# A change to a kernel

A Trainium2 kernel in Tile. Each change is traced through the code before it is run; then its result is given, and at the end why.

## The inputs

From the reference program:

~~~python
kernel_name = 'mk_prb_d2_jaxref_r4_c83c49'
~~~

The reference program's inputs, by name, type and shape:

~~~text
L0_attn_x: float32 [4, 2048, 256]
L0_attn_Wa: float32 [256, 256]
L0_attn_Wx: float32 [256, 256]
L0_attn_ba: float32 [256]
L0_attn_bx: float32 [256]
L0_attn_Lam: float32 [256]
L0_ffn_Wq: float32 [256, 1024]
L0_ffn_bq: float32 [1024]
L0_ffn_Wk: float32 [256, 1024]
L0_ffn_bk: float32 [1024]
L0_ffn_Wv: float32 [256, 1024]
L0_ffn_bv: float32 [1024]
L0_ffn_Wr: float32 [256, 16]
L0_ffn_br: float32 [16]
L0_ffn_Wo: float32 [256, 256]
L0_ffn_bo: float32 [256]
L1_attn_W_q: float32 [256, 256]
L1_attn_b_q: float32 [256]
L1_attn_W_k: float32 [256, 256]
L1_attn_b_k: float32 [256]
L1_attn_W_v: float32 [256, 256]
L1_attn_b_v: float32 [256]
L1_attn_W_o: float32 [256, 256]
L1_attn_b_o: float32 [256]
L1_ffn_W_r: float32 [256, 256]
L1_ffn_W_k: float32 [256, 256]
L1_ffn_W_v: float32 [256, 256]
L1_ffn_mu_r: float32 [256]
L1_ffn_mu_k: float32 [256]
~~~

## The kernel

This version passes the check below. Parts that the changes do not touch are left out, as marked.

~~~python
import math
from contextlib import ExitStack, contextmanager
import concourse.bass as bass
import concourse.tile as tile
from concourse import mybir
from concourse.masks import make_identity
from concourse._compat import with_exitstack
FP = mybir.dt.float32
BF = mybir.dt.bfloat16
U32 = mybir.dt.uint32
AF = mybir.ActivationFunctionType
ALU = mybir.AluOpType
AX = mybir.AxisListType
ENGINES = (mybir.EngineType.PE, mybir.EngineType.Activation, mybir.EngineType.DVE, mybir.EngineType.Pool)
P = 128
QB = 512
# ... lines 17 to 19 left out
def in_order(tc):
    traced = tc.nc.cur_bb.bb.instructions
    start = len(traced)
    yield
    last = {}
    for i in traced[start:]:
        if i.engine not in ENGINES:
            continue
        if i.engine in last:
            tc.add_manual_dep(i, last[i.engine].name,
                              mybir.DependencyInfo(mybir.DependencyClass.NoSync, mybir.DependencyReason.DATA),
                              reason="in_order")
        last[i.engine] = i
class Later:
    def __init__(self):
        self.waiting = []
    def put(self, slots, work):
        self.waiting.append([slots, work])
    def slot(self):
# ... lines 39 to 42 left out
        for _, work in due:
            work()
    def finish(self):
        while self.waiting:
            self.slot()
def steps(stream, count):
    for _ in range(count):
        if next(stream, StopIteration) is StopIteration:
            return False
    return True
@with_exitstack
def two_layers(ctx: ExitStack, tc: tile.TileContext, x, Wa, Wx, ba, bx, Lam,
               Wq, bq, Wk, bk, Wv, bv, Wr, br, Wo, bo,
               Wq1, bq1, Wk1, bk1, Wv1, bv1, Wo1, bo1,
               W_r, W_k, W_v, mu_r, mu_k, out):
    nc = tc.nc
    PE, ACT, DVE, POOL, SP = nc.tensor, nc.scalar, nc.vector, nc.gpsimd, nc.sync
    B, T, D = x.shape
    assert D == 2 * P and T % 1024 == 0
    NT = T // P
    NQ = T // QB
# ... lines 64 to 72 stand in the diff
    c1 = ctx.enter_context(tc.tile_pool(name="c1", bufs=2))
# ... lines 74 to 97 stand in the diff
        for q in range(NQ):
            SP.dma_start(rows_of(both, 4 * q, 4), src[:, 4 * q:4 * q + 4, :])
        return both
    def rows_of(both, n, count):
        n0 = n % (NT // 2)
        return both[n // (NT // 2)][:, n0:n0 + count, :]
    x_next = load_x(0)
    ident = const.tile([P, P], FP, tag="ident", name="ident")
    make_identity(nc, ident)
    mean_w = const.tile([P, P], FP, tag="mean_w", name="mean_w")
    POOL.memset(mean_w, 1.0 / T)
    ident_b = const.tile([P, P], BF, tag="ident_b", name="ident_b")
    DVE.tensor_copy(ident_b, ident)
    cmask = const.tile([P, P], BF, tag="cmask", name="cmask")
    POOL.memset(cmask, 0.0)
    POOL.affine_select(out=cmask, in_=cmask, compare_op=ALU.is_ge, fill=MASKED, base=0,
# ... lines 114 to 121 stand in the diff
        ACT.dma_start(t, w.rearrange("(c p) f -> p c f", p=P))
        return t
    def load_row(v, name):
        t = const.tile([P, v.shape[0]], FP, tag=name, name=name)
# ... lines 126 to 151 stand in the diff
    wr, br_b = load_w(Wr, "wr"), load_row(br, "br_b")
# ... lines 153 to 159 stand in the diff
        POOL.memset(t, 0.0)
        for c in range(2):
            POOL.tensor_copy(t[:, c, :].rearrange("p (h s) -> p h s", s=32)[:, :, 0:DH1],
# ... lines 163 to 169 stand in the diff
        t = const.tile([P, 2, D], FP, tag=name, name=name)
        ps = bank().rearrange("p (c d) -> p c d", c=2)
        for c in range(2):
            for d in range(2):
                PE.transpose(ps[:, c, d * P:(d + 1) * P], n[:, d, c * P:(c + 1) * P], ident)
# ... lines 175 to 227 stand in the diff
                    PE.transpose(ps[:, i * P:(i + 1) * P], y[:, q * QB + i * P:q * QB + (i + 1) * P], ident)
# ... lines 229 to 249 stand in the diff
        top = sm.tile([P, 8], FP, tag="top", name=f"top_{b}")
        idx = sm.tile([P, 8], U32, tag="idx", name=f"idx_{b}")
        DVE.max(top, dist)
# ... lines 253 to 315 stand in the diff
            for c in range(2):
                for i in range(2):
# ... lines 318 to 347 stand in the diff
                self.pT = half_tile(f"pT_{self.name}").rearrange("p (n q) -> p n q", q=P)
            for i in range(2):
                tr = bank()
                for n in range(4):
                    PE.transpose(tr[:, n * P:(n + 1) * P], self.p[j][:, i, n * P:(n + 1) * P], ident)
                n0 = 8 * i + 4 * j
                (DVE.tensor_copy if i == 0 else ACT.copy)(self.pT[:, n0:n0 + 4, :],
                                                          tr.rearrange("p (n q) -> p n q", q=P))
        def weigh(self):
            acc = bank()
            N = NT // 2
            for n in range(N):
                for i in range(2):
                    PE.matmul(acc[i * DH:(i + 1) * DH, 0:P], lhsT=self.v[i][:, n, self.k * DH:(self.k + 1) * DH],
                              rhs=self.pT[:, 8 * i + n, :], start=(n == 0), stop=(n == N - 1))
            self.o = c1.tile([P, P], FP, tag="o", name=f"o_{self.name}")
            ACT.copy(self.o, acc[:, 0:P])
            self.rc = sm.tile([P, 1], FP, tag="rc", name=f"rc_{self.name}")
            DVE.tensor_reduce(self.rc, self.sums, AX.X, ALU.add)
            DVE.reciprocal(self.rc, self.rc)
        def project(self):
            ps = bank()
# ... lines 370 to 398 stand in the diff
                second.weigh()
# ... lines 400 to 412 stand in the diff
        for q in range(NQ):
            blk = slice(q * QB, (q + 1) * QB)
            for w, bias, dst in ((wq1, bq1_c, qT), (wk1, bk1_c, kT)):
                ps = own_bank()
                for c in range(2):
                    PE.matmul(ps, lhsT=w[:, c, g * P:(g + 1) * P], rhs=xT[c][:, blk],
                              start=(c == 0), stop=(c == 1))
# ... lines 420 to 427 stand in the diff
                t = 2 * n + i
# ... lines 429 to 439 stand in the diff
            self.own = kc == q
            self.n = (t + 1) * P if self.own else QB
            self.qs = slice(q * QB + t * P, q * QB + (t + 1) * P)
            self.ks = slice(kc * QB, kc * QB + self.n)
            self.qT, self.kT, self.mx, self.s = qT, kT, mx[:, t, :, kc:kc + 1], [None] * 4
        def scores(self, h):
            self.s[h] = own_bank()
            PE.matmul(self.s[h][:, 0:self.n], lhsT=self.qT[strip(h), self.qs], rhs=self.kT[strip(h), self.ks],
                      start=True, stop=not self.own)
            if not self.own:
                self.reduce(h)
        def mask(self):
            for h in range(4):
                PE.matmul(self.s[h][:, self.n - P:self.n], lhsT=ident_b, rhs=cmask, start=False, stop=True)
            for h in range(4):
                self.reduce(h)
        def reduce(self, h):
            DVE.tensor_reduce(self.mx[:, h, :], self.s[h][:, 0:self.n], AX.X, ALU.max)
    class Weights:
        def __init__(self, q, t, g, qT, kT, vs, acc):
# ... lines 460 to 466 stand in the diff
            c0 = self.c0
            if self.p[h // 2] is None:
                self.p[h // 2] = pex.tile([P, 2, QB], FP, tag="p", name=f"p1_{h // 2}")
            p, s = self.p[h // 2], own_bank()
            PE.matmul(s[:, c0:QB], lhsT=self.kT[strip(h), self.ks],
                      rhs=self.qT[strip(h), self.q0 + c0:self.q0 + QB], start=True, stop=True)
            ACT.activation(p[:, h % 2, c0:QB], s[:, c0:QB], AF.Exp, scale=SC1)
            if self.own and h % 2 == 1:
                POOL.affine_select(out=p[:, :, c0:c0 + P], in_=p[:, :, c0:c0 + P], compare_op=ALU.is_ge,
                                   fill=0.0, base=0, pattern=[[0, 2], [1, P]], channel_multiplier=-1)
        def weigh(self, lo, hi):
# ... lines 478 to 494 stand in the diff
                for q in range(NQ):
                    mx = sm.tile([P, 4, 4, q + 1], FP, tag="mx1", name=f"mx1_{b}_{g}_{q}",
                                 padded_shape=[P, 4, 4, NQ])
                    for t in range(4):
                        for kc in range(q + 1):
                            yield Maxima(q, t, kc, *qk[g], mx)
                            if q == NQ - 1 and g + 1 < NG and (t * (q + 1) + kc) % 2 == 1:
                                later.put(1, lambda p=projecting[g + 1]: steps(p, 1))
                    turn_maxima(g, q, mx)
        def turn_maxima(g, q, mx):
            nm, qT = nms[q % 2], qk[g][0]
            DVE.tensor_reduce(nm.rearrange("p t (h s) -> p t h s", s=32)[:, :, :, DH1:DH1 + 1], mx,
                              AX.X, ALU.max, negate=True)
            def rest():
                ps = own_bank()
                for t in range(4):
                    PE.transpose(ps[:, t * P:(t + 1) * P], nm[:, t, :], ident)
                blk = slice(q * QB, (q + 1) * QB)
                DVE.tensor_tensor(qT[:, blk], ps, qT[:, blk], ALU.add)
            later.put(1, rest)
        def attending():
            for g in range(NG):
                for q in range(NQ):
                    for t in range(4 * q + 4):
                        yield g, q, Weights(q, t, g, *qk[g], vs, acc)
        def divide(g, q):
            o = c2_tile(f"o1_{b}_{g}_{q}")
            ACT.copy(o, acc)
            def rest():
                tp = own_bank()
                for t in range(4):
                    PE.transpose(tp[:, t * P:(t + 1) * P], o[:, t * P:(t + 1) * P], ident)
                tp = tp.rearrange("p (t h s) -> p t h s", h=4, s=32)
                rc = sm.tile([P, 4, 4, 1], FP, tag="rc1", name=f"rc1_{b}_{g}_{q}")
                DVE.reciprocal(rc, tp[:, :, :, DH1:DH1 + 1])
                to = rows_of(vals, 4 * q, 4)[:, :, g * 64:(g + 1) * 64]
# ... lines 531 to 538 stand in the diff
            g, q, unit = before
            if unit.last:
                divide(g, q)
        ms = maxima()
        valuing = values1(b, xT, vs)
        for _ in range(4 * NQ + 2):
            m = next(ms)
            for h in range(4):
                m.scores(h)
            if m.own:
                m.mask()
# ... lines 550 to 556 stand in the diff
                    for h in range(4):
                        m.scores(h)
                    m.mask()
                groups = ((), (2, 0, 3, 1))
            else:
                groups = ((2, 3), (0, 1))
            for half_, heads in enumerate(groups):
                for h in heads:
                    w.scores(h)
                    if m is not None and not m.own:
                        m.scores((h + 2) % 4)
                if before is not None:
                    lo, hi = (half_, half_ + 1) if not before[2].first else (0, 2 * half_)
                    before[2].weigh(lo * QB // 2, hi * QB // 2)
                    if half_ == 1:
# ... lines 572 to 585 stand in the diff
            m = c4_tile(f"{n}_{b}_{q}")
            lo = 1 if q == 0 else 0
            for c in range(2):
                if lo:
                    POOL.memset(m[:, c, 0:1], 0.0)
                DVE.tensor_scalar(m[:, c, lo:QB], xT[c][:, q * QB - 1 + lo:(q + 1) * QB - 1],
                                  om[:, c:c + 1], None, ALU.mult)
                DVE.scalar_tensor_tensor(m[:, c, :], xT[c][:, q * QB:(q + 1) * QB], mu[:, c:c + 1],
                                         m[:, c, :], ALU.mult, ALU.add)
            mixed.append(m)
            yield
        xr, xk = mixed
        ka = c4_tile(f"ka_{b}_{q}")
        for d in range(2):
            ps = own_bank()
            for c in range(2):
                PE.matmul(ps, lhsT=w_kT[:, c, d * P:(d + 1) * P], rhs=xk[:, c, :], start=(c == 0), stop=(c == 1))
            ACT.activation(ka[:, d, :], ps, AF.Relu)
            POOL.tensor_tensor(ka[:, d, :], ka[:, d, :], ka[:, d, :], ALU.mult)
            yield
        av = c4_tile(f"av_{b}_{q}")
        for c in range(2):
# ... lines 608 to 614 stand in the diff
            for i in range(2):
                t = 2 * u + i
                ts_ = slice(t * P, (t + 1) * P)
                o = slice(i * D, (i + 1) * D)
                for c in range(2):
                    PE.matmul(rr[:, o], lhsT=xr[:, c, ts_], rhs=w_rT[:, c, :], start=(c == 0), stop=(c == 1))
                for c in range(2):
                    PE.matmul(ar[:, o], lhsT=av[:, c, ts_], rhs=wo1[:, c, :], start=(c == 0), stop=(c == 1))
# ... lines 623 to 630 stand in the diff
            DVE.tensor_tensor(xs, ar, xs, ALU.add)
# ... lines 632 to 655 stand in the diff
        'L1_attn_W_q', 'L1_attn_b_q', 'L1_attn_W_k', 'L1_attn_b_k', 'L1_attn_W_v', 'L1_attn_b_v',
        'L1_attn_W_o', 'L1_attn_b_o',
        'L1_ffn_W_r', 'L1_ffn_W_k', 'L1_ffn_W_v', 'L1_ffn_mu_r', 'L1_ffn_mu_k']
def kernel(**inputs):
    import numpy as _np
    import concourse.bacc as _bacc
    import concourse.tile as _tile
    from concourse import mybir as _mybir
    from concourse.bass_utils import run_bass_kernel_spmd as _run
    nc = _bacc.Bacc("TRN2", target_bir_lowering=False, num_devices=1)
    arrays, args = {}, []
    for name in _INS:
        a = _np.ascontiguousarray(inputs[name])
        arrays[f"in_{name}_dram"] = a
        args.append(nc.dram_tensor(f"in_{name}_dram", a.shape, _mybir.dt.from_np(a.dtype), kind="ExternalInput").ap())
    shape = inputs['L0_attn_x'].shape
    args.append(nc.dram_tensor("out_0_dram", shape, _mybir.dt.float32, kind="ExternalOutput").ap())
# ... lines 673 to 676 left out
~~~

## The check

Each version is built for the chip and then run in the instruction-level simulator with its race detector on. The run must end, and the outputs must be finite and agree with the reference within bounds. A version can fail by a data race, a semaphore race, a deadlock, NaN or inf, wrong values, a read of memory that it has not written, or a refusal by the build. The simulator fills memory that was never written with NaN and refuses most reads of bytes that still belong to an earlier tile. Tile gives a tile its slot at its first write; tiles of one tag take their slots in the order in which the code first writes them, while other ready work may be reordered; a deadlock over slots is found when the kernel is built. The race detector takes semaphore waits and drains, with what follows from them, as order. Queue order serves between TensorE's matmuls and transposes, except in the row-tile case below; on another engine it does not order a compute instruction's write after an earlier compute instruction's read, whatever the distance. It also counts as data races, when nothing orders them, two engines on one PSUM bank and 32-partition quadrant, reads included; two matmuls from different row tiles of one tiling mode into one bank and quadrant; and two Pool instructions in which different Q7 cores both read or both write the same 16 partitions, the cores being counted from each operand's start partition. A wait on an engine's compute instruction covers its earlier compute instructions. Most reads of SBUF or PSUM bytes last written under another tensor's name are refused, padding included.

## Change 1, to the kernel above

~~~diff
--- before.py
+++ after.py
@@ -64,9 +64,10 @@
     NH, NA, DH = 16, 4, 64
     NG, DH1 = 4, 16
     SC0 = 1.0 / math.sqrt(DH)
+    LN8 = math.log(8.0)
     SC1 = 1.0 / math.sqrt(DH1)
     const = ctx.enter_context(tc.tile_pool(name="const", bufs=1))
-    half = ctx.enter_context(tc.tile_pool(name="half", bufs=14))
+    half = ctx.enter_context(tc.tile_pool(name="half", bufs=15))
     pex = ctx.enter_context(tc.tile_pool(name="pex", bufs=4))
     c4 = ctx.enter_context(tc.tile_pool(name="c4", bufs=4))
     c2 = ctx.enter_context(tc.tile_pool(name="c2", bufs=2))
@@ -74,24 +75,20 @@
     hw = ctx.enter_context(tc.tile_pool(name="hw", bufs=NA))
     sm = ctx.enter_context(tc.tile_pool(name="sm", bufs=2))
     psum = ctx.enter_context(tc.tile_pool(name="psum", bufs=1, space=bass.MemoryType.PSUM))
-    pairs = [psum.tile([P, 2, QB], FP, tag=f"ps{i}", name=f"ps{i}") for i in range(4)]
-    banks = [pairs[i // 2][:, i % 2, :] for i in range(8)]
+    banks = [psum.tile([P, QB], FP, tag=f"bank{i}", name=f"bank{i}") for i in range(8)]
     def half_tile(name):
         return half.tile([P, T], FP, tag="half", name=name)
     def c4_tile(name):
         return c4.tile([P, 2, QB], FP, tag="c4", name=name)
     def c2_tile(name):
         return c2.tile([P, QB], FP, tag="c2", name=name)
-    turn = {"pair": 0, "bank": 0, "own": 0}
-    def score_pair():
-        turn["pair"] = (turn["pair"] + 1) % 2
-        return pairs[turn["pair"]]
+    turn = {"high": 0, "seven": 0}
     def bank():
-        turn["bank"] = (turn["bank"] + 1) % 4
-        return banks[4 + turn["bank"]]
+        turn["high"] = (turn["high"] + 1) % 4
+        return banks[4 + turn["high"]]
     def own_bank():
-        turn["own"] = (turn["own"] + 1) % 7
-        return banks[turn["own"]]
+        turn["seven"] = (turn["seven"] + 1) % 7
+        return banks[turn["seven"]]
     def load_x(b):
         src = x[b].rearrange("(n p) d -> p n d", p=P)
         both = [half_tile(f"x_{b}_{i}").rearrange("p (n d) -> p n d", d=D) for i in range(2)]
@@ -114,8 +111,12 @@
                        pattern=[[-1, P]], channel_multiplier=1)
     eps_c = const.tile([P, 1], FP, tag="eps", name="eps_c")
     POOL.memset(eps_c, EPS)
-    one_c = const.tile([P, 1], FP, tag="one", name="one_c")
-    POOL.memset(one_c, 1.0)
+    quarter_c = const.tile([P, 1], FP, tag="quarter", name="quarter_c")
+    POOL.memset(quarter_c, 0.25)
+    heads_row = const.tile([P, NH], FP, tag="heads_row", name="heads_row")
+    POOL.iota(heads_row, pattern=[[1, NH]], base=0, channel_multiplier=0,
+              allow_small_or_imprecise_dtypes=True)
+    DVE.memset(banks[7], 0.0)
     def load_w(w, name, pool=None, tag=None):
         cols = w.shape[1]
         t = (pool or const).tile([P, 2, cols], FP, tag=tag or name, name=name)
@@ -126,26 +127,37 @@
         ACT.dma_start(t, v.partition_broadcast(P))
         return t
     wa, wx = load_w(Wa, "wa"), load_w(Wx, "wx")
-    rows = c4.tile([14, P], FP, tag="c4", name="rows")
+    rows = c4.tile([18, P], FP, tag="c4", name="rows")
     POOL.memset(rows, 0.0)
-    for i, v in enumerate((ba, bx, Lam, mu_r, mu_k)):
+    for i, v in enumerate((ba, bx, Lam, mu_r, mu_k, bo, bv1)):
         ACT.dma_start(rows[2 * i:2 * i + 2, :], v.rearrange("(c p) -> c p", p=P))
-    ACT.dma_start(rows[10:14, :].rearrange("g (j s) -> g j s", s=32)[:, :, 0:DH1],
+    ACT.dma_start(rows[14:18, :].rearrange("g (j s) -> g j s", s=32)[:, :, 0:DH1],
                   bq1.rearrange("(g j d) -> g j d", j=4, d=DH1))
     rowk = c4.tile([NG, P], FP, tag="c4", name="rowk")
     POOL.memset(rowk, 0.0)
     POOL.memset(rowk.rearrange("g (j s) -> g j s", s=32)[:, :, DH1:DH1 + 1], 1.0)
     ACT.dma_start(rowk.rearrange("g (j s) -> g j s", s=32)[:, :, 0:DH1],
                   bk1.rearrange("(g j d) -> g j d", j=4, d=DH1))
-    cols = const.tile([P, 18], FP, tag="cols", name="cols")
+    rowb = c4.tile([3 * NH, P], FP, tag="c4", name="rowb")
+    for i, v in enumerate((bq, bk, bv)):
+        for j in range(2):
+            ACT.dma_start(rowb[i * NH:(i + 1) * NH, j * DH:(j + 1) * DH], v.rearrange("(h d) -> h d", d=DH))
+    cols = const.tile([P, 22 + 3 * NH], FP, tag="cols", name="cols")
     pv = bank()
-    PE.transpose(pv[:, 0:14], rows, ident[:14, :14])
-    PE.transpose(pv[:, 14:18], rowk, ident[:NG, :NG])
-    DVE.tensor_copy(cols, pv[:, 0:18])
-    ba_c, bx_c, mu_rc, mu_kc = cols[:, 0:2], cols[:, 2:4], cols[:, 6:8], cols[:, 8:10]
-    bq1_c, bk1_c = cols[:, 10:14], cols[:, 14:18]
+    PE.transpose(pv[:, 0:18], rows, ident[:18, :18])
+    PE.transpose(pv[:, 18:22], rowk, ident[:NG, :NG])
+    PE.transpose(pv[:, 22:22 + 3 * NH], rowb, ident[:3 * NH, :3 * NH])
+    DVE.tensor_copy(cols, pv[:, 0:22 + 3 * NH])
+    mu_rc, mu_kc, bo_c, bv1_c = cols[:, 6:8], cols[:, 8:10], cols[:, 10:12], cols[:, 12:14]
+    bq1_c, bk1_c = cols[:, 14:18], cols[:, 18:22]
+    head_biases = cols[:, 22:22 + 3 * NH].rearrange("p (v h) -> p v h", h=NH)
+    half_b = const.tile([P, 4], FP, tag="half_b", name="half_b")
+    DVE.tensor_scalar(half_b, cols[:, 0:4], 0.5, None, ALU.mult)
+    ba_c, bx_c = half_b[:, 0:2], half_b[:, 2:4]
     a_c = const.tile([P, 2], FP, tag="a_c", name="a_c")
     ACT.activation(a_c, cols[:, 4:6], AF.Sigmoid)
+    ACT.activation(a_c, a_c, AF.Ln)
+    DVE.tensor_scalar(a_c, a_c, -0.5 * LN8, None, ALU.add)
     omm = const.tile([P, 4], FP, tag="omm", name="omm")
     DVE.tensor_scalar(omm, cols[:, 6:10], -1.0, 1.0, ALU.mult, ALU.add)
     omm_r, omm_k = omm[:, 0:2], omm[:, 2:4]
@@ -153,7 +165,6 @@
     wo2 = const.tile([P, NA, D], FP, tag="wo2", name="wo2")
     for i in range(2):
         ACT.dma_start(wo2[i * DH:(i + 1) * DH, :, :], Wo.rearrange("(k d) e -> d k e", d=DH))
-    bo_b = load_row(bo, "bo_b")
     def padded(w, name):
         n = load_w(w, name + "_n", c4, "c4")
         t = const.tile([P, 2, NG * P], FP, tag=name, name=name)
@@ -163,7 +174,7 @@
                              n[:, c, :].rearrange("p (h d) -> p h d", d=DH1))
         return t
     wq1, wk1 = padded(Wq1, "wq1"), padded(Wk1, "wk1")
-    wv1, bv1_b = load_w(Wv1, "wv1"), load_row(bv1, "bv1_b")
+    wv1 = load_w(Wv1, "wv1")
     wo1, bo1_b = load_w(Wo1, "wo1"), load_row(bo1, "bo1_b")
     def transposed(w, name):
         n = load_w(w, name + "_n", c4, "c4")
@@ -175,53 +186,65 @@
         DVE.tensor_copy(t, ps)
         return t
     w_rT, w_kT, w_vT = transposed(W_r, "w_rT"), transposed(W_k, "w_kT"), transposed(W_v, "w_vT")
+    DVE.tensor_scalar(w_vT, w_vT, 0.5, None, ALU.mult)
     nms = []
     for i in range(2):
         nm = const.tile([P, 4, P], FP, tag=f"nm{i}", name=f"nm{i}")
         POOL.memset(nm, 0.0)
         nms.append(nm)
-    def normed_T(xt, name):
-        st = sm.tile([P, NT, 6], FP, tag="st", name=f"st_{name}")
-        mv = sm.tile([P, NT, 2], FP, tag="mv", name=f"mv_{name}")
-        for t in range(NT):
-            DVE.bn_stats(st[:, t, :], rows_of(xt, t, 1)[:, 0, :])
-            DVE.bn_aggr(mv[:, t, :], st[:, t, :])
-        rs = sm.tile([P, NT], FP, tag="rs", name=f"rs_{name}")
-        ACT.activation(rs, mv[:, :, 1:2].rearrange("p n o -> p (n o)"), AF.Sqrt, bias=eps_c)
-        DVE.reciprocal(rs, rs)
-        xT = [half_tile(f"xT_{name}_{c}") for c in range(2)]
-        for q in range(NQ):
-            xn = c4_tile(f"xn_{name}_{q}").rearrange("p a (b d) -> p (a b) d", d=D)
+    class Norm:
+        def __init__(self, xt, name, bank):
+            self.xt, self.name, self.bank = xt, name, bank
+            self.st = sm.tile([P, NT, 6], FP, tag="st", name=f"st_{name}")
+            self.mv = sm.tile([P, NT, 2], FP, tag="mv", name=f"mv_{name}")
+            self.rs = sm.tile([P, NT], FP, tag="rs", name=f"rs_{name}")
+            self.xT = [half_tile(f"xT_{name}_{c}") for c in range(2)]
+        def stats(self, t):
+            DVE.bn_stats(self.st[:, t, :], rows_of(self.xt, t, 1)[:, 0, :])
+            DVE.bn_aggr(self.mv[:, t, :], self.st[:, t, :])
+        def root(self, t, n):
+            ACT.activation(self.rs[:, t:t + n], self.mv[:, t:t + n, 1:2].rearrange("p n o -> p (n o)"),
+                           AF.Sqrt, bias=eps_c)
+        def inverse(self, t, n):
+            DVE.reciprocal(self.rs[:, t:t + n], self.rs[:, t:t + n])
+        def rows(self, q, i0, i1):
+            if i0 == 0:
+                self.xn = c4_tile(f"xn_{self.name}_{q}").rearrange("p a (b d) -> p (a b) d", d=D)
+            for i in range(i0, i1):
+                t = 4 * q + i
+                DVE.tensor_scalar(self.xn[:, i, :], rows_of(self.xt, t, 1)[:, 0, :], self.mv[:, t, 0:1],
+                                  self.rs[:, t:t + 1], ALU.subtract, ALU.mult)
+        def turn(self, q, c, copy):
+            ps = self.bank()
             for i in range(4):
-                t = 4 * q + i
-                DVE.tensor_scalar(xn[:, i, :], rows_of(xt, t, 1)[:, 0, :], mv[:, t, 0:1], rs[:, t:t + 1],
-                                  ALU.subtract, ALU.mult)
-            for c in range(2):
-                ps = bank()
-                for i in range(4):
-                    PE.transpose(ps[:, i * P:(i + 1) * P], xn[:, i, c * P:(c + 1) * P], ident)
-                (ACT.copy if c == 0 else DVE.tensor_copy)(xT[c][:, q * QB:(q + 1) * QB], ps)
-        return xT
-    def recurrence(b, xT, xt):
+                PE.transpose(ps[:, i * P:(i + 1) * P], self.xn[:, i, c * P:(c + 1) * P], ident)
+            copy(self.xT[c][:, q * QB:(q + 1) * QB], ps)
+    def recurrence(b, xT, xt, added):
+        hs = []
         for h in range(2):
             at, bt, y = (half_tile(f"{n}_{b}_{h}") for n in ("at", "bt", "y"))
+            hs.append((at, bt, y))
             for w, bias, dst in ((wa, ba_c, at), (wx, bx_c, bt)):
                 for q in range(NQ):
                     ps = bank()
                     for c in range(2):
                         PE.matmul(ps, lhsT=w[:, c, h * P:(h + 1) * P], rhs=xT[c][:, q * QB:(q + 1) * QB],
                                   start=(c == 0), stop=(c == 1))
-                    ACT.activation(dst[:, q * QB:(q + 1) * QB], ps, AF.Sigmoid, bias=bias[:, h:h + 1])
+                    ACT.activation(dst[:, q * QB:(q + 1) * QB], ps, AF.Tanh, bias=bias[:, h:h + 1], scale=0.5)
                     yield
-            ACT.activation(at, at, AF.Exp, scale=-math.log(8.0))
-            DVE.tensor_scalar(at, at, a_c[:, h:h + 1], None, ALU.mult)
-            POOL.tensor_tensor(bt, bt, xT[h], ALU.mult)
-            POOL.tensor_tensor(y, at, at, ALU.mult)
-            ACT.activation(y, y, AF.Sqrt, bias=one_c, scale=-1.0)
-            POOL.tensor_tensor(bt, bt, y, ALU.mult)
-            yield
+            ACT.activation(at, at, AF.Exp, scale=-0.5 * LN8, bias=a_c[:, h:h + 1])
+            DVE.scalar_tensor_tensor(bt, bt, 1.0, xT[h], ALU.add, ALU.mult)
+            ACT.activation(y, at, AF.Square)
+            yield
+        for at, bt, y in hs:
+            ACT.activation(y, y, AF.Sqrt, bias=quarter_c, scale=-0.25)
+        yield
+        for h, (at, bt, y) in enumerate(hs):
+            DVE.tensor_tensor(bt, bt, y, ALU.mult)
             DVE.tensor_tensor_scan(y, at, bt, 0.0, ALU.mult, ALU.add)
-            yield
+            DVE.tensor_scalar(y, y, added[:, h:h + 1], None, ALU.add)
+            yield
+        for h, (at, bt, y) in enumerate(hs):
             for q in range(NQ):
                 ps = bank()
                 for i in range(4):
@@ -229,21 +252,27 @@
                 xs = rows_of(xt, 4 * q, 4)[:, :, h * P:(h + 1) * P]
                 DVE.tensor_tensor(xs, ps.rearrange("p (n d) -> p n d", d=P), xs, ALU.add)
                 yield
-    def choose(b, xT):
+    class Chosen:
+        pass
+    def choose(b, xT, ch):
         s = sm.tile([P, 2], FP, tag="xsum", name=f"xsum_{b}")
         for c in range(2):
             DVE.tensor_reduce(s[:, c:c + 1], xT[c], AX.X, ALU.add)
-        ws = sm.tile([P, 2, NH], FP, tag="ws", name=f"ws_{b}")
-        ps = bank()
+            yield
+        ws = sm.tile([P, 2, NH], FP, tag="ws", name=f"ws_{b}", bufs=1)
         for c in range(2):
             DVE.tensor_scalar(ws[:, c, :], wr[:, c, :], s[:, c:c + 1], None, ALU.mult)
+        yield
+        ps = own_bank()
         for c in range(2):
             PE.matmul(ps[:, 0:NH], lhsT=mean_w, rhs=ws[:, c, :], start=(c == 0), stop=(c == 1))
         dist = sm.tile([P, NH], FP, tag="dist", name=f"dist_{b}")
         DVE.tensor_tensor(dist, ps[:, 0:NH], br_b, ALU.add)
         m = sm.tile([P, 4], FP, tag="gm", name=f"gm_{b}")
         DVE.tensor_reduce(m[:, 0:1], dist, AX.X, ALU.max, negate=True)
+        yield
         ACT.activation(dist, dist, AF.Exp, bias=m[:, 0:1])
+        yield
         DVE.tensor_reduce(m[:, 1:2], dist, AX.X, ALU.add)
         DVE.reciprocal(m[:, 1:2], m[:, 1:2])
         DVE.tensor_scalar(dist, dist, m[:, 1:2], None, ALU.mult)
@@ -253,63 +282,78 @@
         DVE.max_index(idx, top, dist)
         g = sm.tile([P, 5], FP, tag="g", name=f"g_{b}")
         DVE.tensor_scalar(m[:, 2:3], top[:, 0:1], -1.0, None, ALU.mult)
+        yield
         ACT.activation(g[:, 0:NA], top[:, 0:NA], AF.Exp, bias=m[:, 2:3])
         ACT.activation(g[:, 4:5], m[:, 2:3], AF.Exp)
+        wq_v, wk_v, wv_v = (w.rearrange("(c p) f -> p c f", p=P) for w in (Wq, Wk, Wv))
+        ch.wv = hw.tile([P, 2, NA * DH], FP, tag="wv", name=f"wv_{b}", bufs=1)
+        ch.wq, ch.wk = [], []
+        for k in range(NA):
+            h = nc.values_load(idx[0:1, k:k + 1], engines=[mybir.EngineType.SP],
+                               min_val=0, max_val=NH - 1)
+            sel = bass.ds(h * DH, DH)
+            wq_ = hw.tile([P, 2, DH], FP, tag="wq", name=f"wq_{b}_{k}")
+            wk_ = hw.tile([P, 2, DH], FP, tag="wk", name=f"wk_{b}_{k}")
+            SP.dma_start(wq_, wq_v[:, :, sel])
+            SP.dma_start(wk_, wk_v[:, :, sel])
+            SP.dma_start(ch.wv[:, :, k * DH:(k + 1) * DH], wv_v[:, :, sel])
+            ch.wq.append(wq_)
+            ch.wk.append(wk_)
+        yield
         DVE.tensor_reduce(m[:, 3:4], g[:, 0:NA], AX.X, ALU.add)
         DVE.tensor_scalar(g[:, 4:5], g[:, 4:5], float(NH - NA), m[:, 3:4], ALU.mult, ALU.add)
         DVE.reciprocal(g[:, 4:5], g[:, 4:5])
         DVE.tensor_scalar(g[:, 0:NA], g[:, 0:NA], g[:, 4:5], None, ALU.mult)
-        heads = []
-        wq_v, wk_v, wv_v = (w.rearrange("(c p) f -> p c f", p=P) for w in (Wq, Wk, Wv))
-        wv_ = hw.tile([P, 2, NA * DH], FP, tag="wv", name=f"wv_{b}", bufs=1)
-        bv_ = hw.tile([P, NA * DH], FP, tag="bv", name=f"bv_{b}", bufs=1)
+        at = sm.tile([P, NA], FP, tag="at_", name=f"at_{b}")
+        DVE.tensor_copy(at, idx[:, 0:NA])
+        hot = sm.tile([P, NA, NH], FP, tag="hot", name=f"hot_{b}", bufs=1)
+        DVE.tensor_tensor(hot, at.unsqueeze(2).to_broadcast([P, NA, NH]),
+                          heads_row.unsqueeze(1).to_broadcast([P, NA, NH]), ALU.is_equal)
+        ch.bias = sm.tile([P, 3, NA], FP, tag="bias", name=f"bias_{b}")
+        yield
+        for i in range(3):
+            pick = sm.tile([P, NA, NH], FP, tag="pick", name=f"pick_{b}_{i}", bufs=1)
+            DVE.tensor_tensor(pick, hot, head_biases[:, i, :].unsqueeze(1).to_broadcast([P, NA, NH]), ALU.mult)
+            DVE.tensor_reduce(ch.bias[:, i, :], pick, AX.X, ALU.add)
+            DVE.tensor_tensor(ch.bias[:, i, :], ch.bias[:, i, :], g[:, 0:NA], ALU.mult)
+        DVE.tensor_scalar(ch.bias[:, 0, :], ch.bias[:, 0, :], SC0, None, ALU.mult)
+        yield
+        ps = own_bank()
+        for c in range(2):
+            for k in range(NA):
+                PE.matmul(ps[:, c:c + 1], lhsT=wo2[0:DH, k, c * P:(c + 1) * P], rhs=ch.bias[0:DH, 2, k:k + 1],
+                          start=(k == 0), stop=(k == NA - 1))
+        ch.added = sm.tile([P, 2], FP, tag="added", name=f"added_{b}")
+        DVE.tensor_tensor(ch.added, ps[:, 0:2], bo_c, ALU.add)
+        yield
         for k in range(NA):
-            h = nc.values_load(idx[0:1, k:k + 1], engines=[mybir.EngineType.SP],
-                               min_val=0, max_val=NH - 1)
-            sel = bass.ds(h * DH, DH)
-            own = slice(k * DH, (k + 1) * DH)
-            wq_ = hw.tile([P, 2, P], FP, tag="wq", name=f"wq_{b}_{k}")
-            wk_ = hw.tile([P, 2, DH], FP, tag="wk", name=f"wk_{b}_{k}")
-            bqk = hw.tile([P, 2], FP, tag="bqk", name=f"bqk_{b}_{k}")
-            for i in range(2):
-                half_ = slice(i * DH, (i + 1) * DH)
-                SP.dma_start(wq_[:, :, half_], wq_v[:, :, sel])
-                SP.dma_start(bqk[half_, 0:1], bq[sel].rearrange("(d o) -> d o", o=1))
-                SP.dma_start(bqk[half_, 1:2], bk[sel].rearrange("(d o) -> d o", o=1))
-            SP.dma_start(wk_, wk_v[:, :, sel])
-            SP.dma_start(wv_[:, :, own], wv_v[:, :, sel])
-            SP.dma_start(bv_[:, own], bv[sel].partition_broadcast(P))
-            gk = g[:, k:k + 1]
+            gk, wq_, wk_, own = g[:, k:k + 1], ch.wq[k], ch.wk[k], slice(k * DH, (k + 1) * DH)
             DVE.tensor_scalar(wq_, wq_, gk, SC0, ALU.mult, ALU.mult)
-            DVE.tensor_scalar(bqk[:, 0:1], bqk[:, 0:1], gk, SC0, ALU.mult, ALU.mult)
-            DVE.tensor_scalar(bqk[:, 1:2], bqk[:, 1:2], gk, None, ALU.mult)
             DVE.tensor_scalar(wk_, wk_, gk, None, ALU.mult)
-            DVE.tensor_scalar(wv_[:, :, own], wv_[:, :, own], gk, None, ALU.mult)
-            DVE.tensor_scalar(bv_[:, own], bv_[:, own], gk, None, ALU.mult)
-            heads.append((wq_, wk_, bqk))
-        return heads, wv_, bv_
+            DVE.tensor_scalar(ch.wv[:, :, own], ch.wv[:, :, own], gk, None, ALU.mult)
+            yield
     HT = T // 2
     NJ = HT // QB
-    def values0(b, xT, wv_, bv_):
-        v = [half_tile(f"v0_{b}_{i}").rearrange("p (n f) -> p n f", f=NA * DH) for i in range(2)]
+    def values0(b, xT, wv_, v):
         for n in range(NT // 2):
-            ps = bank().rearrange("p (n d) -> p n d", n=2)
+            ps = bank()
             for i in range(2):
                 t = 2 * n + i
                 for c in range(2):
-                    PE.matmul(ps[:, i, :], lhsT=xT[c][:, t * P:(t + 1) * P], rhs=wv_[:, c, :],
+                    PE.matmul(ps[:, i * D:(i + 1) * D], lhsT=xT[c][:, t * P:(t + 1) * P], rhs=wv_[:, c, :],
                               start=(c == 0), stop=(c == 1))
-            DVE.tensor_tensor(rows_of(v, 2 * n, 2), ps,
-                              bv_.unsqueeze(1).to_broadcast([P, 2, NA * DH]), ALU.add)
-        return v
-    def project0(b, k, xT, head, qT, kT):
-        wq_, wk_, bqk = head
+            (DVE.tensor_copy if n % 2 else ACT.copy)(rows_of(v, 2 * n, 2), ps.rearrange("p (n d) -> p n d", d=D))
+            yield
+    def project0(b, k, xT, ch, qT, kT):
+        wq_, wk_ = ch.wq[k], ch.wk[k]
         for q in range(NQ):
             blk = slice(q * QB, (q + 1) * QB)
             ps = bank()
             for c in range(2):
-                PE.matmul(ps, lhsT=wq_[:, c, :], rhs=xT[c][:, blk], start=(c == 0), stop=(c == 1))
-            ACT.activation(qT[:, blk], ps, AF.Identity, bias=bqk[:, 0:1])
+                for i in range(2):
+                    PE.matmul(ps[i * DH:(i + 1) * DH, :], lhsT=wq_[:, c, :], rhs=xT[c][:, blk],
+                              start=(c == 0), stop=(c == 1))
+            ACT.activation(qT[:, blk], ps, AF.Identity, bias=ch.bias[:, 0, k:k + 1])
             yield
         for j in range(NJ):
             ps = bank()
@@ -318,30 +362,32 @@
                     k0 = i * HT + j * QB
                     PE.matmul(ps[i * DH:(i + 1) * DH, :], lhsT=wk_[:, c, :], rhs=xT[c][:, k0:k0 + QB],
                               start=(c == 0), stop=(c == 1))
-            ACT.activation(kT[:, j * QB:(j + 1) * QB], ps, AF.Identity, bias=bqk[:, 1:2])
+            ACT.activation(kT[:, j * QB:(j + 1) * QB], ps, AF.Identity, bias=ch.bias[:, 1, k:k + 1])
             yield
     class Tile0:
         def __init__(self, b, k, t, qT, kT, v, xt):
             self.name = f"{b}_{k}_{t}"
             self.k, self.t, self.qT, self.kT, self.v, self.xt = k, t, qT, kT, v, xt
-            self.s, self.p = [], []
+            self.p = []
         def scores(self, j):
-            s = score_pair()
-            self.s.append(s)
             if j == 0:
-                self.mx = sm.tile([P, NJ], FP, tag="mx0", name=f"mx0_{self.name}")
+                self.mx = sm.tile([P, 2 * NJ], FP, tag="mx0", name=f"mx0_{self.name}")
             for i in range(2):
                 half_ = slice(i * DH, (i + 1) * DH)
-                PE.matmul(s[:, i, :], lhsT=self.qT[half_, self.t * P:(self.t + 1) * P],
+                PE.matmul(banks[2 * j + i], lhsT=self.qT[half_, self.t * P:(self.t + 1) * P],
                           rhs=self.kT[half_, j * QB:(j + 1) * QB], start=True, stop=True)
-            DVE.tensor_reduce(self.mx[:, j:j + 1], s, AX.XY, ALU.max)
+            for i in range(2):
+                n = 2 * j + i
+                DVE.tensor_reduce(self.mx[:, n:n + 1], banks[n], AX.X, ALU.max)
         def exponentials(self):
             nm = sm.tile([P, 1], FP, tag="nm0", name=f"nm0_{self.name}")
             DVE.tensor_reduce(nm, self.mx, AX.X, ALU.max, negate=True)
-            self.sums = sm.tile([P, NJ], FP, tag="sums", name=f"sums_{self.name}", bufs=4)
+            self.sums = sm.tile([P, 2 * NJ], FP, tag="sums", name=f"sums_{self.name}", bufs=4)
             for j in range(NJ):
                 p = pex.tile([P, 2, QB], FP, tag="p", name=f"p0_{self.name}_{j}")
-                ACT.activation(p, self.s[j], AF.Exp, bias=nm, accum_out=self.sums[:, j:j + 1])
+                for i in range(2):
+                    n = 2 * j + i
+                    ACT.activation(p[:, i, :], banks[n], AF.Exp, bias=nm, accum_out=self.sums[:, n:n + 1])
                 self.p.append(p)
         def turn(self, j):
             if j == 0:
@@ -370,29 +416,54 @@
             PE.matmul(ps[:, 0:D], lhsT=self.o, rhs=wo2[:, self.k, :], start=True, stop=True)
             xs = rows_of(self.xt, self.t, 1)[:, 0, :]
             DVE.scalar_tensor_tensor(xs, ps[:, 0:D], self.rc, xs, ALU.mult, ALU.add)
-    def attention0(b, xT, xt, chosen, recurring):
-        heads, wv_, bv_ = chosen
-        def projected(k):
-            qT = half_tile(f"q0_{b}_{k}")
-            kT = c4.tile([P, HT], FP, tag="k0", name=f"k0_{b}_{k}", bufs=2)
-            return (qT, kT), project0(b, k, xT, heads[k], qT, kT)
-        qk, projecting = projected(0)
-        steps(projecting, 100)
-        v = values0(b, xT, wv_, bv_)
+    def attention0(b, xT, xt, ch, recurring, first, v):
+        qk, following = first, None
+        background = recurring
         tiles = [None] * 3
+        norm = Norm(xt, f"1_{b}", bank)
+        norming = iter(())
+        def all_blocks():
+            for q in range(NQ):
+                norm.root(4 * q, 4)
+                yield
+                norm.inverse(4 * q, 4)
+                norm.rows(q, 0, 2)
+                yield
+                yield
+                norm.rows(q, 2, 4)
+                yield
+                for c in range(2):
+                    norm.turn(q, c, ACT.copy)
+                    yield
+                    yield
         for n in range(NA * NT + 3):
             k, t = divmod(n, NT)
             if t == 0 and 0 < k < NA:
                 steps(projecting, 100)
-                qk = qk_next
+                qk = following
             new = Tile0(b, k, t, *qk, v, xt) if k < NA else None
             last, second, third = tiles
+            if t == NT - 6 and k + 1 < NA:
+                following = half_tile(f"q0_{b}_{k + 1}"), c4.tile([P, HT], FP, tag="k0", name=f"k0_{b}_{k + 1}", bufs=2)
+                projecting = project0(b, k + 1, xT, ch, *following)
             if new:
                 new.scores(0)
                 new.scores(1)
+                if t >= NT - 6 and k + 1 < NA:
+                    steps(projecting, 1)
+                elif n >= (NA - 1) * NT + 6:
+                    if n == (NA - 1) * NT + 6:
+                        norming = all_blocks()
+                    steps(norming, 1)
                 new.exponentials()
+            else:
+                steps(norming, 1)
             if third:
                 third.project()
+                if n - 3 >= (NA - 1) * NT:
+                    norm.stats(n - 3 - (NA - 1) * NT)
+            steps(norming, 1)
+            steps(background, 1)
             if last:
                 last.turn(0)
             if second:
@@ -400,13 +471,10 @@
             if last:
                 last.turn(1)
             tiles = [new, last, second]
-            if k == 0:
-                steps(recurring, 2)
-            if t == NT - 8 and k + 1 < NA:
-                qk_next, projecting = projected(k + 1)
-            if t >= NT - 8 and k + 1 < NA:
-                steps(projecting, 1)
-        steps(recurring, 100)
+        steps(background, 100)
+        steps(norming, 100)
+        return norm.xT
+    VT = 6
     def strip(h):
         return slice(32 * h, 32 * h + 32)
     def project1(b, g, xT, qT, kT):
@@ -420,8 +488,8 @@
                 ACT.activation(dst[:, blk], ps, AF.Identity, bias=bias[:, g:g + 1])
                 yield
     def values1(b, xT, vs):
-        for i in range(NQ):
-            POOL.memset(vs[i][:, :, :, DH1:32], 1.0)
+        for v in vs:
+            POOL.memset(v[:, :, :, DH1:DH1 + 1], 1.0)
         for n in range(NT // 2):
             ps = own_bank()
             for i in range(2):
@@ -429,11 +497,8 @@
                 for c in range(2):
                     PE.matmul(ps[:, i * D:(i + 1) * D], lhsT=xT[c][:, t * P:(t + 1) * P],
                               rhs=wv1[:, c, :], start=(c == 0), stop=(c == 1))
-            n0 = 2 * n % 4
-            DVE.tensor_tensor(vs[n // 2][:, n0:n0 + 2, :, 0:DH1],
-                              ps.rearrange("p (n h d) -> p n h d", n=2, d=DH1),
-                              bv1_b.rearrange("p (h d) -> p h d", d=DH1).unsqueeze(1)
-                              .to_broadcast([P, 2, 4 * NG, DH1]), ALU.add)
+            n0 = 2 * n % VT
+            ACT.copy(vs[2 * n // VT][:, n0:n0 + 2, :, 0:DH1], ps.rearrange("p (n h d) -> p n h d", n=2, d=DH1))
             yield
     class Maxima:
         def __init__(self, q, t, kc, qT, kT, mx):
@@ -460,7 +525,7 @@
             self.own, self.c0 = t >= 4 * q, max(t - 4 * q, 0) * P
             self.first, self.last = t == 0, t == 4 * q + 3
             self.ks, self.q0 = slice(t * P, (t + 1) * P), q * QB
-            self.v = [vs[t // 4][:, t % 4, 4 * g + h, :] for h in range(4)]
+            self.v = [vs[t // VT][:, t % VT, 4 * g + h, :] for h in range(4)]
             self.qT, self.kT, self.acc = qT, kT, acc
             self.p = [None, None]
         def scores(self, h):
@@ -478,17 +543,18 @@
             lo = max(lo, self.c0)
             if lo < hi:
                 for h in range(4):
-                    PE.matmul(self.acc[strip(h), lo:hi], lhsT=self.v[h], rhs=self.p[h // 2][:, h % 2, lo:hi],
+                    PE.matmul(self.acc[32 * h:32 * h + DH1 + 1, lo:hi], lhsT=self.v[h], rhs=self.p[h // 2][:, h % 2, lo:hi],
                               start=self.first, stop=self.last)
-    def layer1(b, xT, x1):
-        vs = [half_tile(f"v1_{b}_{i}").rearrange("p (n h s) -> p n h s", h=4 * NG, s=32) for i in range(NQ)]
+    def layer1(b, xT, x1, prepare):
+        vs = [half_tile(f"v1_{b}_{i}")[:, 0:VT * 4 * NG * (DH1 + 1)]
+              .rearrange("p (n h s) -> p n h s", h=4 * NG, s=DH1 + 1) for i in range(3)]
         vals = [half_tile(f"vals1_{b}_{i}").rearrange("p (n d) -> p n d", d=D) for i in range(2)]
         qk = [[half_tile(f"{n}1_{b}_{g}") for n in "qk"] for g in range(NG)]
         projecting = [project1(b, g, xT, *qk[g]) for g in range(NG)]
         acc = banks[7]
         later = Later()
         mixing = []
-        x_next = [None]
+        preparing = iter(())
         def maxima():
             for g in range(NG):
                 steps(projecting[g], 2 * NQ)
@@ -531,8 +597,6 @@
                 DVE.tensor_tensor(to.rearrange("p t (h d) -> p t h d", d=DH1), tp[:, :, :, 0:DH1],
                                   rc.to_broadcast([P, 4, 4, DH1]), ALU.mult)
                 if g == NG - 1:
-                    if q == 0 and b + 1 < B:
-                        x_next[0] = load_x(b + 1)
                     mixing.append(channel_mix(b, q, xT, x1, vals))
             later.put(2, rest)
         def finish_block(before):
@@ -550,7 +614,7 @@
             steps(valuing, 1)
             later.slot()
         before = None
-        for g, q, w in attending():
+        for n, (g, q, w) in enumerate(attending()):
             m = next(ms, None)
             if m is None or m.own:
                 if m is not None:
@@ -572,14 +636,24 @@
                         finish_block(before)
                 later.slot()
             before = (g, q, w)
+            if g == 1 and n % 40 < NT:
+                xs = rows_of(x1, n % 40, 1)[:, 0, :]
+                POOL.tensor_tensor(xs, xs, bo1_b, ALU.add)
             if mixing and not steps(mixing[0], 1):
                 mixing.pop(0)
+            if g == NG - 1:
+                if q == 0 and w.first:
+                    preparing = prepare()
+                elif q > 0:
+                    steps(preparing, 1 if m is not None else 2)
         before[2].weigh(0, QB)
         finish_block(before)
         later.finish()
-        while mixing:
-            steps(mixing.pop(0), 1000)
-        return x_next[0]
+        steps(preparing, 100)
+        def rest():
+            for mix in mixing:
+                yield from mix
+        return rest()
     def channel_mix(b, q, xT, x1, vals):
         mixed = []
         for n, mu, om in (("xr", mu_rc, omm_r), ("xk", mu_kc, omm_k)):
@@ -608,7 +682,7 @@
             ps = own_bank()
             for i in range(4):
                 PE.transpose(ps[:, i * P:(i + 1) * P], rows_of(vals, 4 * q + i, 1)[:, 0, c * P:(c + 1) * P], ident)
-            (ACT.copy if c == 0 else DVE.tensor_copy)(av[:, c, :], ps)
+            ACT.activation(av[:, c, :], ps, AF.Identity, bias=bv1_c[:, c:c + 1])
             yield
         for u in range(2):
             ar, rr, kv = own_bank(), own_bank(), own_bank()
@@ -623,8 +697,8 @@
                 for c in range(2):
                     PE.matmul(kv[:, o], lhsT=ka[:, c, ts_], rhs=w_vT[:, c, :], start=(c == 0), stop=(c == 1))
             sg = c2_tile(f"sg_{b}_{q}_{u}")
-            ACT.activation(sg, rr, AF.Sigmoid)
-            DVE.tensor_tensor(sg, kv, sg, ALU.mult)
+            ACT.activation(sg, rr, AF.Tanh, scale=0.5)
+            DVE.scalar_tensor_tensor(sg, sg, 1.0, kv, ALU.add, ALU.mult)
             n0 = 4 * q + 2 * u
             xo = rows_of(x1, n0, 2)
             xs = xo.rearrange("p n d -> p (n d)")
@@ -632,24 +706,53 @@
             POOL.tensor_tensor(xs, xs, sg, ALU.add)
             SP.dma_start(out[b].rearrange("(n p) d -> p n d", p=P)[:, n0:n0 + 2, :], xo)
             yield
-    for b in range(B):
-        xt = x_next
-        xT = normed_T(xt, f"0_{b}")
-        heads = choose(b, xT)
-        recurring = recurrence(b, xT, xt)
-        steps(recurring, 8)
-        for n in range(NT):
-            xs = rows_of(xt, n, 1)[:, 0, :]
-            POOL.tensor_tensor(xs, xs, bo_b, ALU.add)
-        with in_order(tc):
-            attention0(b, xT, xt, heads, recurring)
-        x1 = xt
-        xT = normed_T(x1, f"1_{b}")
-        for n in range(NT):
-            xs = rows_of(x1, n, 1)[:, 0, :]
-            POOL.tensor_tensor(xs, xs, bo1_b, ALU.add)
-        with in_order(tc):
-            x_next = layer1(b, xT, x1)
+    def prepared(b, ready):
+        xt = load_x(b)
+        norm = Norm(xt, f"0_{b}", own_bank)
+        ch = Chosen()
+        ready.append((xt, norm.xT, ch))
+        def go():
+            for t in range(0, NT, 2):
+                norm.stats(t)
+                norm.stats(t + 1)
+                yield
+            norm.root(0, NT)
+            yield
+            norm.inverse(0, NT)
+            for q in range(NQ):
+                norm.rows(q, 0, 2)
+                yield
+                norm.rows(q, 2, 4)
+                yield
+                for c in range(2):
+                    norm.turn(q, c, DVE.tensor_copy)
+                    yield
+            yield from choose(b, norm.xT, ch)
+        return go()
+    with in_order(tc):
+        ready = []
+        steps(prepared(0, ready), 100)
+        mixing = iter(())
+        for b in range(B):
+            xt, xT, ch = ready.pop()
+            recurring = recurrence(b, xT, xt, ch.added)
+            for _ in range(8):
+                steps(recurring, 1)
+                steps(mixing, 1)
+            steps(mixing, 100)
+            v = [half_tile(f"v0_{b}_{i}").rearrange("p (n f) -> p n f", f=NA * DH) for i in range(2)]
+            q0, k0 = half_tile(f"q0_{b}_0"), c4.tile([P, HT], FP, tag="k0", name=f"k0_{b}_0", bufs=2)
+            valuing, projecting = values0(b, xT, ch.wv, v), project0(b, 0, xT, ch, q0, k0)
+            for i in range(10):
+                steps(recurring, 1)
+                steps(valuing, 1)
+                if i >= 4:
+                    steps(projecting, 1)
+            steps(recurring, 2)
+            x1 = xt
+            xT = attention0(b, xT, xt, ch, recurring, (q0, k0), v)
+            mixing = layer1(b, xT, x1, lambda: prepared(b + 1, ready) if b + 1 < B else iter(()))
+        steps(mixing, 100)
 _INS = ['L0_attn_x', 'L0_attn_Wa', 'L0_attn_Wx', 'L0_attn_ba', 'L0_attn_bx', 'L0_attn_Lam',
         'L0_ffn_Wq', 'L0_ffn_bq', 'L0_ffn_Wk', 'L0_ffn_bk', 'L0_ffn_Wv', 'L0_ffn_bv',
         'L0_ffn_Wr', 'L0_ffn_br', 'L0_ffn_Wo', 'L0_ffn_bo',
~~~

### Trace

1. The diff, in order.
   - `LN8` is added; `half` goes from 14 to 15 bufs.
   - PSUM pairs become eight `bankN` tiles, with `bank()` over 4..7 and `own_bank()` over 0..6.
   - `one_c` becomes `quarter_c`; `heads_row` and a memset of bank 7 are added.
   - `rows` grows to 18 partitions, `rowb` [48, P] is new, `cols` has 70 columns, and `half_b` and `a_c` are reworked.
   - `bo_b` and `bv1_b` go; `w_vT` is halved.
   - `normed_T` becomes class `Norm` (tags st, mv, rs, half, c4).
   - `recurrence` uses Tanh and adds `added`.
   - `choose` becomes a generator filling `Chosen`; `wq` shrinks and biases come by one-hot.
   - `values0`, `project0` and `Tile0` are changed; `attention0` interleaves `Norm` 1_b.
   - `values1` and `vs` pack 17 columns, VT=6, three tiles; `weigh` writes 17 rows per strip.
   - `layer1` runs the next batch's preparation, and `channel_mix` uses Tanh and `bv1_c`.
   - The driver runs wholly under `in_order`.

2. Space. Three `vs` tiles of 6 blocks cover NT=16, so T=2048 and a half tile is 8192 B.
   - half 122880, pex 16384, c4 16384 + k0 8192, c2 4096, c1 1024, hw 6144: 175104.
   - const: idents, mean and mask 1536; small columns 128; wa, wx, wr, br 4288; cols, half_b, a_c, omm 384; wo2 4096; wq1 and wk1 8192; wv1, wo1, bo1_b 5120; three transposed weights 6144; nm 4096: 33984.
   - sm with 32-byte padding is about 3456.
   - The total is 212544 against about 212,800 (about 208 KiB, the usable figure of the Trainium skill's SBUF page). It fits by about 300 bytes, a thin margin.

3. Does the unchanged `x_next = load_x(0)` clash with `load_x(0)` inside `prepared(0)`? Two half tiles are written and never read, so each is released after its DMA. Repeated names already occur, as with `p1_{h // 2}`. Nothing holds their slots.

4. Biases. `rows` receives seven vectors in rows 0..13 and bq1 in 14..17, after a memset. `rowb` is written in full: 3 × 16 rows, both 64-column halves. All three transposes start at row 0 and land in columns 0:18, 18:22 and 22:70. `cols` is written up to 70 before `head_biases` reads it. `bo_c` is 10:12 and `bv1_c` 12:14, matching the row order.

5. Algebra. exp(-0.5·LN8·tanh + ln a - 0.5·LN8) equals a·8^(-sigmoid). (tanh+1)·x times sqrt(0.25 - 0.25·a²) equals sigmoid·x·sqrt(1-a²). In the channel mix, 0.5·`w_vT` with (tanh+1) restores the sigmoid. The value bias passes through Wo into `added` once, since softmax weights sum to one. The values agree.

6. PSUM. `Tile0.scores` puts its row tiles 0 and 64 into different banks: 0 and 1, then 2 and 3. In `project0` the two column halves occupy different quadrants, so their start flags do not clear each other, by the zero-region rule of the Trainium skill's PSUM page. `weigh` starts on quadrants 0, 32, 64, 96. `ACT.copy(o, acc)` also reads rows 17..31 of each strip; these were written by the bank 7 memset and later `bank()` outputs under the same tile, and are finite.

7. Half slots. At g=3's first unit the live tiles are x1 2, xT 2, vs 3, vals 2, qk[3] 2: 11. The next x makes 13 and the next xT 15, exactly the pool. The next recurrence begins when qk and vs are dead. For c4, a mix holds at most xr, xk, ka, then xr, ka, av, with one `xn` beside them: 4 of 4. No cycle appears.

8. Step counts. `recurrence` has 29 steps: 20 come before `attention0` and 9 in its loop, so it ends by n=8. `prepared` needs 39 of its 100. `project0` has 6, matching i=4..9 and t=10..15.

9. `Norm` inside `attention0`: are the mv columns written before `norm.root` reads them? The pipeline is `last, second, third = tiles` and `tiles = [new, last, second]`, so `third` is tile n-3. `norm.stats(n - 3 - (NA - 1) * NT)` therefore runs as follows:
   - n=51 writes column 0.
   - n=52 writes column 1.
   - n=53 writes column 2.
   - n=54 writes column 3.

10. The consumer. At n=54, k=3 and t=6, so `t >= NT - 6 and k + 1 < NA` is false and `elif n >= (NA - 1) * NT + 6` is taken. `norming = all_blocks()` is followed at once by `steps(norming, 1)`. The first `next` executes `norm.root(0, 4)`, whose read is `self.mv[:, t:t + n, 1:2]`, columns 0..3. This stands above `new.exponentials()`, `third.project()` and `norm.stats(3)` in the same iteration. The read of column 3 is traced before its only writer.

11. Could an earlier write cover column 3? `mv_1_0` is the second tile of tag mv with two bufs, and `mv_0_0` holds the other slot. Only `stats` writes mv and nothing memsets it. Could Tile reorder to cure it? A read traced first makes the later `bn_aggr` a write after read, so the aggregation waits for the Sqrt; the order is fixed the wrong way round.

12. Consequence. The second `steps(norming, 1)` of n=54 inverts rs[:, 0:4], and rs column 3 is never recomputed. `norm.rows(0, 2, 4)` would multiply row block 3 by it. Each block has 8 yields at two per trip, so `root(4, 4)` falls at n=58, before `stats(7)`. The same fault repeats; block 3 falls at n=66, before `stats(15)`. The offsets use (NA-1)·NT on both sides, so this does not depend on T.

13. Remaining places. `bo1_b` is added for n=40..55, once per row block, after 1_b's normalisation and before mixing. `vs` ones are written at column 16 of every block before any `weigh`. For batch 0, `prepared` calls `stats` for all 16 tiles before `norm.root(0, NT)`, so that use is sound.

14. Weighing. Space is tight but adds up, and the slot counts close. The early Sqrt read of mv column 3 in batch 0 is certain on every schedule and is met before any output. The bytes hold the simulator's NaN fill, so NaN would follow if the run went on; the root event is a read of memory never written. The forecast is failure by that read.

Verdict before the run: it reads memory that it has not written, or goes out of bounds (chance of passing: 4 in 100).

### Result

The version read memory that it had not written, or went out of bounds.

~~~text
RuntimeError: Attempt to read data for sbuf tensor mv_1_0_583 (id: 87) accessed memory that's partially uninitialized
~~~

## Trying a fix

Steps 9 to 12 found this: mv_1_0 in the message is the first batch's mv tile of Norm 1_b, and column 3 is its unwritten part. Starting all_blocks one trip later puts each root(4q, 4) at n=55+4q, behind stats(4q+3) at n=54+4q.

~~~diff
--- before.py
+++ after.py
@@ -452,6 +452,6 @@
                 if t >= NT - 6 and k + 1 < NA:
                     steps(projecting, 1)
-                elif n >= (NA - 1) * NT + 6:
-                    if n == (NA - 1) * NT + 6:
+                elif n >= (NA - 1) * NT + 7:
+                    if n == (NA - 1) * NT + 7:
                         norming = all_blocks()
                     steps(norming, 1)
~~~

The roots now fall at n=55, 59 and 63, and the fourth runs in steps(norming, 100) after stats(15) at n=66. Every block takes eight of those steps at most, and no tile is added. Space and step parity stay the same. The remaining risk is a fault in the packed values or the next batch's preparation that the early stop hid; nothing in the printed lines shows one. Chance of passing: 82 in 100.

The patched version passed the check.

The pass confirms that the later start closes the read and that no second fault stood behind it in the simulator; the patched version was not run on a chip. It cures the fault. One number is off: "each root(4q, 4) at n=55+4q" fails for q=3, since the loop ends at n=66. A leading `yield` in `all_blocks` looks sufficient too, untested.

## Why change 1 failed

The deciding rule, from the order of the code and the message: every statistic that a read covers must be traced before that read, because a read traced first turns the later write into a write after read. Before the change `normed_T` filled all of `mv` ahead of its Sqrt. By the code a chip would be harmed: rs column 3 would come from stale bytes and scale row block 3 (not run).

The trace in hindsight. Steps 9 and 10 decided it and hold; step 11 rightly excluded another writer of the column and a rescue by reordering. Step 12's repeats at n=58 and n=66 recount correctly, and the patched version removes them too. It passed with the space, slot and bias code of steps 2 to 8 unchanged. That settles the doubts over the thin margin, the 15 half slots and the 4 c4 slots as far as the build and simulator go. None of the deciding steps rests on left-out lines.

To carry over. When a monolithic normalisation is split into generator steps interleaved with the pipeline that produces its rows, compute for each block the trip and the place within the trip of both the last statistic written and the first read that covers it. Equal trip numbers are a fault if the consumer is advanced higher in the loop body.
